# A change to a kernel

A Trainium2 kernel in raw Bass. Each change is traced through the code before it is run; then its result is given, and at the end why.

## The inputs

From the reference program:

~~~python
kernel_name = 'mk_decoder_postln_d1_seqx_r4_be1f2b'
~~~

The reference program's inputs, by name, type and shape:

~~~text
x: float32 [16, 128, 256]
ctx_1024: float32 [16, 128, 256]
L0_attn_Wq: float32 [256, 256]
L0_attn_bq: float32 [256]
L0_attn_Wk: float32 [256, 256]
L0_attn_bk: float32 [256]
L0_attn_Wv: float32 [256, 256]
L0_attn_bv: float32 [256]
L0_attn_Wo: float32 [256, 256]
L0_attn_bo: float32 [256]
L0_attn_ln_g: float32 [256]
L0_attn_ln_b: float32 [256]
L0_xattn_Wq: float32 [256, 256]
L0_xattn_bq: float32 [256]
L0_xattn_Wk: float32 [256, 256]
L0_xattn_bk: float32 [256]
L0_xattn_Wv: float32 [256, 256]
L0_xattn_bv: float32 [256]
L0_xattn_Wo: float32 [256, 256]
L0_xattn_bo: float32 [256]
L0_ffn_wg1: float32 [256, 64]
L0_ffn_bg1: float32 [64]
L0_ffn_wg2: float32 [64, 8]
L0_ffn_w_in: float32 [8, 256, 512]
L0_ffn_w_out: float32 [8, 512, 256]
~~~

## The kernel

This version passes the check below. Parts that the changes do not touch are left out, as marked.

~~~python
from contextlib import ExitStack
import numpy as np
import concourse.bass as bass
from concourse import mybir
f32 = mybir.dt.float32
f16 = mybir.dt.float16
bf16 = mybir.dt.bfloat16
ACT = mybir.ActivationFunctionType
ALU = mybir.AluOpType
AX = mybir.AxisListType
NB, S, D = 16, 128, 256
NH, DH = 16, 16
NE, HID, G = 8, 512, 64
P = 128
KC = D // P
HC = HID // P
WSCALE = 256.0
PSCALE = 64.0
EPS = 1e-5
GT = 2
EARLY = 10
EDGE = (0, EARLY, 14, NB)
NG = len(EDGE) - 1
HALVES = 2
TW = HALVES * P
UNITS = (2 * NB * S + NE * (P - 1)) // P
SMALL = NE + (UNITS - NE) % 2
BIG = (UNITS - SMALL) // HALVES
MAXT = BIG + SMALL
FULL = -(-(2 * S * EARLY - NE * (TW - 1)) // TW)
MID = -(-(2 * S * NB - NE * (TW - 1)) // TW)
NX = 7
AHEAD = MAXT - BIG
CAP = NB * S + TW
RW = D + 6
RB, RG, RI = D, D + 2, D + 4
SPARE = MAXT * TW
CQV, CK, CK2, CV2, NHL = 0, 512, 768, 1024, 1280
FO, FQ2, FO2, NFL = 0, 256, 512, 768
SO, SK2, SO2 = 768, 1280, 1792
RQV, RO, RV2, RO2, NROW = 0, 512, 768, 1024, 1280
VK, VK2, VQ2, VG, VB, NVEC = 0, 2, 4, 6, 8, 10
def decoder_layer(nc, x, ctx, wpack, rows, vecs, wg1, bg1, wg2, w_in, w_out, out):
    bkt = nc.dram_tensor("bkt", (NE * CAP + TW, RW), f32).ap()
    parts = nc.dram_tensor("parts", (SPARE + 2 * NB * S, D), f32).ap()
    es = ExitStack()
    with es:
        def sb(name, shape, dt=f32):
            return es.enter_context(nc.sbuf_tensor(name, shape, dt))
        def pair(name, shape, dt=f32):
            return [sb(f"{name}{i}", shape, dt) for i in range(2)]
        def sem(name):
            return es.enter_context(nc.semaphore(name))
        ident = sb("ident", [P, P])
        identb = sb("identb", [P, P], bf16)
        blockmask = sb("blockmask", [P, P])
        mask2 = sb("mask2", [P, 2])
        bq2m = sb("bq2m", [P, 2, KC])
        pick = sb("pick", [P, 4, P], bf16)
        onesq = sb("onesq", [P, 2, 32])
        mean = sb("mean", [P, P])
        neghalf = sb("neghalf", [P, NB])
        rowb = sb("rowb", [P, NROW])
        vec = sb("vec", [P, NVEC])
        bv2 = sb("bv2", [P, KC])
        weights = sb("weights", [P, 4096])
        wh = weights[:, 0:KC * NHL // 2].bitcast(f16).rearrange("p (k n) -> p k n", k=KC)
        wl = weights[:, KC * NHL // 2:KC * NHL].bitcast(f16).rearrange("p (k n) -> p k n", k=KC)
        wf = weights[:, KC * NHL:KC * (NHL + NFL)].rearrange("p (k n) -> p k n", k=KC)
        scratch = sb("scratch", [P, 4096])
        stage = scratch[:, 0:KC * NHL].rearrange("p (k n) -> p k n", k=KC)
        XC = pair("XC", [P, 2 * KC, P])
        XCTh = pair("XCTh", [P, 2 * KC, P], f16)
        XCTl = pair("XCTl", [P, 2 * KC, P], f16)
        XB = pair("XB", [P, D])
        QV = pair("QV", [P, 2 * D])
        qmax = pair("qmax", [P, NH])
        QS = pair("QS", [P, D])
        QE = pair("QE", [P, D])
        qsum = pair("qsum", [P, NH])
        qrec = pair("qrec", [P, NH])
        kmax = pair("kmax", [P, KC])
        knb = pair("knb", [P, KC])
        KE = pair("KE", [P, KC, P])
        ksum = pair("ksum", [P, KC])
        krec = pair("krec", [P, KC])
        QKT = pair("QKT", [P, 2 * KC, P])
        ST = pair("ST", [P, KC, P])
        OT = pair("OT", [P, KC, P])
        bst = [pair(f"bst{n}_", [P, 6]) for n in range(3)]
        mv = [pair(f"mv{n}_", [P, 2]) for n in range(3)]
        veps = [pair(f"veps{n}_", [P, 1]) for n in range(3)]
        rstd = [pair(f"rstd{n}_", [P, 1]) for n in range(3)]
        R = pair("R", [P, 2, D])
        R1, R2 = ([r[:, k, :] for r in R] for k in range(2))
        X1 = pair("X1", [P, D])
# ... lines 97 to 99 left out
        QM = pair("QM", [P, KC, 2, P])
        QMb = [t[:].bitcast(bf16)[:, :, :, 1:2 * P:2] for t in QM]
        K2b = [t[:].bitcast(bf16)[:, :, 1:2 * P:2] for t in K2]
        NM = pair("NM", [P, 4, 32], bf16)
        MT = pair("MT", [P, P], bf16)
        EW = sb("EW", [P, NE, 2, 2048], f16)
        LS = pair("LS", [P, KC, P])
        RS = pair("RS", [P, KC, P])
        NT = pair("NT", [P, 2, KC, P])
        O2T = [t[:, 0, :, :] for t in NT]
        REC = sb("REC", [P, NB, RW])
        X2T = pair("X2T", [P, KC, P])
        rows_all = sb("rows_all", [P, NB, D])
        EX = [rows_all[:, 8 * p:8 * p + 8, :].rearrange("q b d -> q (b d)")
              .rearrange("q (u j t) -> q u j t", u=4, j=4) for p in range(2)]
        TX = [rows_all[:].rearrange("p b d -> p (b d)")[:, HALVES * RW * k:HALVES * RW * (k + 1)]
              .rearrange("p (f w) -> p f w", f=HALVES) for k in range(NX)]
        XR = [scratch[:, EARLY * P + D * k:EARLY * P + D * (k + 1)] for k in range(3)] + [sb("XR3", [P, D])[:]]
# ... lines 118 to 122 left out
        GG = scratch[:, 0:EARLY // 2 * P].rearrange("g (m t) -> g m t", t=P)
        L = sb("L", [P, NB, NE])
        LE = sb("LE", [P, NB, NE])
# ... lines 126 to 130 left out
        LG = sb("LG", [P, EARLY, NE])
        PLC = sb("PLC", [P, EARLY + 1, NE])
# ... lines 133 to 141 left out
        before = sb("before", [P, P], f16)
# ... lines 143 to 158 left out
        origin = sb("origin", [P, NE + 1])
        at_row = sb("at_row", [P, NB, NE])
        spick = sb("spick", [P, 2, NB, NE])
        dest_f = sb("dest_f", [P, 2, NB])
        dest = sb("dest", [P, 2, NB], mybir.dt.int32)
        pad = sb("pad", [P, NE], mybir.dt.int32)
        spot = HALVES * RW * NX
        free = rows_all[:].rearrange("p b d -> p (b d)")[:, spot:]
        passed = free[:, 0:MAXT * (NE + 1)].rearrange("p (t e) -> p t e", e=NE + 1)
        gate = free[:, 216:216 + 4 * MAXT].rearrange("p (t v f) -> p t v f", v=2, f=HALVES)
        home = free[:, 312:312 + 2 * MAXT].bitcast(mybir.dt.int32).rearrange("p (t f) -> p t f", f=HALVES)
        passed0 = sb("passed0", [P, FULL, NE + 1])
        texp_f = sb("texp_f", [P, MAXT])
        down_f = sb("down_f", [P, MAXT])
        base_f = sb("base_f", [P, MAXT])
        texp = sb("texp", [P, MAXT], mybir.dt.int32)
        base = sb("base", [P, MAXT], mybir.dt.int32)
        mine = sb("mine", [P, HALVES, 2])
        picked = sb("picked", [P, 2, HALVES, 2])
        EW_v = EW[:].rearrange("q e l (p n) -> q e l p n", p=2)
        PT = [EW[:, 2 * k:2 * k + 2, :, :].rearrange("q e l n -> q (e l n)").bitcast(f32)
              .rearrange("q (b d) -> q b d", b=NB) for k in range(2)]
        EWF = [scratch[:, 2048 + 1024 * p:3072 + 1024 * p] for p in range(2)]
        TXh = [t[:].bitcast(f16).rearrange("p (c t) -> p c t", c=KC) for t in (QS[0], QS[1])]
        TXl = [t[:].bitcast(f16).rearrange("p (c t) -> p c t", c=KC) for t in (XB[0], XB[1])]
        HF = [scratch[:, 1024 * k:1024 * k + 1024].rearrange("p (h t) -> p h t", h=HC) for k in range(2)]
        HH = [t[:].bitcast(f16).rearrange("p (h t) -> p h t", h=HC) for t in QV]
        HL = [t[:].rearrange("p k d -> p (k d)").bitcast(f16).rearrange("p (h t) -> p h t", h=HC) for t in R]
        Y = [t[:].rearrange("p c t -> p (c t)").rearrange("p (f d) -> p f d", f=HALVES) for t in QKT]
        fst = sb("fst", [P, NB, 6])
        fmv = sb("fmv", [P, NB, 2])
        fnm = sb("fnm", [P, NB])
        fve = sb("fve", [P, NB])
        frs = sb("frs", [P, NB])
        bank = [es.enter_context(nc.psum_tensor(f"bank{i}", [P, 512], f32)) for i in range(8)]
        def chunks(t, n, w=P):
            return t[:, 0:n * w].rearrange("p (c w) -> p c w", c=n)
        s_w_ld = [sem(f"s_w_ld{q}") for q in range(3)]
        s_wo_ld, s_wo2_ld = sem("s_wo_ld"), sem("s_wo2_ld")
        s_rows_ld, s_vec_ld, s_g_ld, s_bv2_ld = sem("s_rows_ld"), sem("s_vec_ld"), sem("s_g_ld"), sem("s_bv2_ld")
        s_bo_ld, s_bo2_ld = sem("s_bo_ld"), sem("s_bo2_ld")
        s_cst, s_cstb = sem("s_cst"), sem("s_cstb")
        s_prep = sem("s_prep")
        s_bo_ps, s_bo_fold, s_bo2_ps, s_bo2_fold = sem("s_bo_ps"), sem("s_bo_fold"), sem("s_bo2_ps"), sem("s_bo2_fold")
        s_wo_fold, s_mean_ps, s_wo_mid = sem("s_wo_fold"), sem("s_mean_ps"), sem("s_wo_mid")
        s_wsp_h, s_wsp_l = sem("s_wsp_h"), sem("s_wsp_l")
        s_xld = [sem(f"s_xld{p}") for p in range(2)]
        s_cld = [sem(f"s_cld{p}") for p in range(2)]
        s_xcT, s_xcTh, s_xcTl, s_xb = sem("s_xcT"), sem("s_xcTh"), sem("s_xcTl"), sem("s_xb")
        s_qv_ps, s_k_ps, s_qv_sb, s_qmax = sem("s_qv_ps"), sem("s_k_ps"), sem("s_qv_sb"), sem("s_qmax")
        s_qs, s_qe, s_qsum, s_qrec, s_qn = sem("s_qs"), sem("s_qe"), sem("s_qsum"), sem("s_qrec"), sem("s_qn")
        s_km, s_knb, s_ke, s_krec = sem("s_km"), sem("s_knb"), sem("s_ke"), sem("s_krec")
        s_qk_ps, s_qkT, s_st_ps, s_st = sem("s_qk_ps"), sem("s_qkT"), sem("s_st_ps"), sem("s_st")
        s_o_ps, s_oT, s_ao_ps = sem("s_o_ps"), sem("s_oT"), sem("s_ao_ps")
        s_bs = [sem(f"s_bs{n}") for n in range(3)]
        s_mv = [sem(f"s_mv{n}") for n in range(3)]
        s_ve = [sem(f"s_ve{n}") for n in range(3)]
        s_rs = [sem(f"s_rs{n}") for n in range(3)]
        s_r1, s_x1, s_x1b, s_x1T, s_x1sb = sem("s_r1"), sem("s_x1"), sem("s_x1b"), sem("s_x1T"), sem("s_x1sb")
        s_kv_ps, s_k2, s_v2 = sem("s_kv_ps"), sem("s_k2"), sem("s_v2")
        s_q2_ps, s_qm0, s_qm1 = sem("s_q2_ps"), sem("s_qm0"), sem("s_qm1")
        s_nat, s_mx, s_mT_ps, s_mT = sem("s_nat"), sem("s_mx"), sem("s_mT_ps"), sem("s_mT")
        s_sc, s_ex, s_pv = sem("s_sc"), sem("s_ex"), sem("s_pv")
        s_ln, s_rec, s_nt, s_two, s_o2T = sem("s_ln"), sem("s_rec"), sem("s_nt"), sem("s_two"), sem("s_o2T")
        s_ao2, s_r2, s_x2, s_x2T, s_x2sb = sem("s_ao2"), sem("s_r2"), sem("s_x2"), sem("s_x2T"), sem("s_x2sb")
        s_gg, s_l_ps = sem("s_gg"), sem("s_l_ps")
        s_gh, s_gcp = sem("s_gh"), sem("s_gcp")
        s_ewld = [sem(f"s_ewld{q}") for q in range(2)]
        s_sel, s_cnt_ps, s_spare = sem("s_sel"), sem("s_cnt_ps"), sem("s_spare")
        s_lcp, s_pcp = sem("s_lcp"), sem("s_pcp")
        s_off, s_gap, s_le, s_second = sem("s_off"), sem("s_gap"), sem("s_le"), sem("s_second")
        s_rec_ok, s_dest, s_home = sem("s_rec_ok"), sem("s_dest"), sem("s_home")
        s_scat = [sem(f"s_scat{g}") for g in range(NG)]
        s_pad, s_padded = sem("s_pad"), sem("s_padded")
        s_tld = [sem(f"s_tld{k}") for k in range(NX)]
        s_tT, s_tTh, s_tTl = sem("s_tT"), sem("s_tTh"), sem("s_tTl")
        s_y, s_tables = sem("s_y"), sem("s_tables")
        s_yld = [sem(f"s_yld{g}") for g in range(NB // GT)]
        s_blank = sem("s_blank")
        s_ewh, s_ewl, s_up, s_hf = sem("s_ewh"), sem("s_ewl"), sem("s_up"), sem("s_hf")
        s_hh, s_hl, s_dn = sem("s_hh"), sem("s_hl"), sem("s_dn")
        s_put = [[sem(f"s_put{k}{f}") for f in range(HALVES)] for k in range(2)]
        s_fst, s_fve, s_frs = sem("s_fst"), sem("s_fve"), sem("s_frs")
        s_fy, s_outs = sem("s_fy"), sem("s_outs")
        s_fadd, s_fnm = sem("s_fadd"), sem("s_fnm")
        B_XC, B_QV, B_KK, B_QK, B_ST, B_O, B_S0, B_AO, B_X1, B_KV = 4, 0, 7, 0, 1, 3, 4, 6, 3, 2
        B_Q2, B_Q2B, B_MT, B_PV, B_AO2, B_X2, B_GH, B_BO2, B_FOLD = 5, 0, 5, 7, 1, 0, 6, 5, 6
        NAT_BANK, SC_BANK = (0, 7, 6, 5), (2, 1, 4, 3)
        LGP = [bank[(7, 5, 5)[g]][:, 0:(EDGE[g + 1] - EDGE[g]) * NE] for g in range(NG)]
        PLP = [bank[(6, 4, 4)[g]][:, 256:256 + (EDGE[g + 1] - EDGE[g] + 1) * NE] for g in range(NG)]
        def group(b):
            return sum(b >= e for e in EDGE[1:NG])
        def halves(t):
            return HALVES if t < BIG else 1
        def upto(t):
            return HALVES * min(t, BIG) + max(t - BIG, 0)
        def put_of(r, f):
            return len(range(r, MAXT if f == 0 else BIG, 2))
        def past(row, back):
            return not isinstance(row, int) or row >= back
        def split3(pe, dst, a_h, a_l, b_h, b_l, n=KC):
            for c in range(n):
                for i, (a, b) in enumerate(((a_h, b_h), (a_h, b_l), (a_l, b_h))):
                    last = pe.matmul(dst, a(c), b(c), start=(c == 0 and i == 0), stop=(c == n - 1 and i == 2))
            return last
        def one(word, emit):
            step, b = word.split(":")
            emit(step, int(b), int(b) % 2, int(b) // 2)
        def pipeline(head, order, emit, tail):
            steps = [(word[:-2], int(word[-1])) for word in order.split()]
            for word in head.split():
                one(word, emit)
            for i in range(3, NB - 1):
                for step, lag in steps:
                    if 0 <= i - lag < NB + 2 * (step in ("weights", "ewh", "ewl")):
                        emit(step, i - lag, (i - lag) % 2, (i - lag) // 2)
            for word in tail.split():
                one(word, emit)
        block = es.enter_context(nc.Block())
        @block.sync
        def _(sp):
            sp.dma_start(vec[:], vecs).then_inc(s_vec_ld, 16)
            sp.dma_start(stage[:, :, 0:512], wpack[:, :, 0:512]).then_inc(s_w_ld[0], 16)
            def load(half, p):
                sp.dma_start(XC[p][:, 0:KC, :].rearrange("p k d -> p (k d)"), x_v[half, p]).then_inc(s_xld[p], 16)
                sp.dma_start(XC[p][:, KC:2 * KC, :].rearrange("p k d -> p (k d)"), ctx_v[half, p]).then_inc(s_cld[p], 16)
            load(0, 0)
            sp.dma_start(stage[:, :, CK:CK + D], wpack[:, :, CK:CK + D]).then_inc(s_w_ld[1], 16)
            sp.dma_start(rowb[:, RQV:RQV + 2 * D], rows[RQV:RQV + 2 * D].partition_broadcast(P)).then_inc(s_rows_ld, 16)
            load(0, 1)
            sp.dma_start(wf[:, :, FO:FO + 2 * D], wpack[:, :, SO:SO + 2 * D]).then_inc(s_wo_ld, 16)
            sp.dma_start(rowb[:, RO:RO + D], rows[RO:RO + D].partition_broadcast(P)).then_inc(s_bo_ld, 16)
            sp.dma_start(stage[:, :, CK2:CK2 + 2 * D], wpack[:, :, SK2:SK2 + 2 * D]).then_inc(s_w_ld[2], 16)
            sp.dma_start(wf[:, :, FO2:FO2 + D], wpack[:, :, SO2:SO2 + D]).then_inc(s_wo2_ld, 16)
            sp.dma_start(bv2[:], rows[RV2:RV2 + D].rearrange("(k p) -> p k", p=P), allow_slow_non_contiguous=True).then_inc(s_bv2_ld, 16)
            sp.dma_start(rowb[:, RO2:RO2 + D], rows[RO2:RO2 + D].partition_broadcast(P)).then_inc(s_bo2_ld, 16)
            sp.dma_start(wg1_f[:], wg1).then_inc(s_g_ld, 16)
            sp.wait_ge(s_blank, 5)
            for q in range(2):
                sp.dma_start(bg1_c[G * q:G * q + G, :], bg1).then_inc(s_g_ld, 16)
                sp.dma_start(wg2_f[G * q:G * q + G, NE * q:NE * q + NE], wg2).then_inc(s_g_ld, 16)
            def rows_of(first, f=HALVES):
                return bkt[first, :].rearrange("(p f) w -> p f w", f=f)
            blanks = blank[:].unsqueeze(1).to_broadcast([P, HALVES, RW])
            sp.dma_start(rows_of(slice(NE * CAP, NE * CAP + TW)), blanks).then_inc(s_spare, 16)
            def emit(step, b, p, half):
                if step == "load" and past(b, 2):
                    sp.wait_ge(s_xcT, b - 1)
                    sp.wait_ge(s_xb, b - 1)
                    load(half, p)
                if step == "weights" and b >= 2:
                    if b >= 4:
                        sp.wait_ge(s_ewl, b - 3)
                    else:
                        sp.wait_ge(s_wsp_l, KC * 3)
                    sp.dma_start(EWF[p].rearrange("p (k n) -> p k n", k=(KC, HC)[p]), (w_in, w_out)[p][half - 1])\
                      .then_inc(s_ewld[p], 16)
            pipeline("load:2 weights:2",
                     "load/0 weights/0", emit, "load:15 weights:15 weights:16 weights:17")
            def tile_load(t):
                if t >= NX:
                    sp.wait_ge(s_y, upto(t - NX + 1))
                if t == BIG:
                    sp.wait_ge(s_tables, 4)
                n = halves(t)
                first = sp.value_load(base[0:1, t:t + 1], min_val=0, max_val=NE * CAP)
                sp.dma_start(TX[t % NX][:, 0:n, :], rows_of(bass.ds(first, n * P), n)).then_inc(s_tld[t % NX], 16)
            sp.wait_ge(s_spare, 16)
            sp.wait_ge(s_pv, 4 * NB)
            sp.wait_ge(s_tables, 1)
            sp.wait_ge(s_scat[0], 16 * 2 * EARLY)
            for t in range(FULL):
                tile_load(t)
            sp.wait_ge(s_tables, 2)
            for g in range(1, NG):
                sp.wait_ge(s_scat[g], 16 * 2 * (EDGE[g + 1] - EDGE[g]))
            for t in range(FULL, NX):
                tile_load(t)
            sp.wait_ge(s_pad, 1)
            for e in range(NE):
                behind = sp.value_load(pad[0:1, e:e + 1], min_val=0, max_val=NE * CAP - TW)
                sp.dma_start(bkt[bass.ds(behind, P), :], blank[:]).then_inc(s_padded, 16)
            for t in range(NX, MID):
                tile_load(t)
            sp.wait_ge(s_padded, 16 * NE)
            sp.wait_ge(s_tables, 3)
            for t in range(MID, MAXT):
                tile_load(t)
            for f in range(HALVES):
                for r in range(2):
                    sp.wait_ge(s_put[r][f], 16 * put_of(r, f))
            for g in range(NB // GT):
                sp.dma_start(PT[0][:, GT * g:GT * g + GT, :],
                             parts[SPARE:SPARE + NB * S].rearrange("(s b) d -> s b d", b=NB)[:, GT * g:GT * g + GT, :])\
                  .then_inc(s_yld[g], 16)
            for g in range(NB // GT):
                sp.wait_ge(s_fy, GT * (g + 1))
                sp.dma_start(out.rearrange("b p d -> (b p) d").rearrange("(s b) d -> s b d", b=NB)[:, GT * g:GT * g + GT, :],
                             rows_all[:, GT * g:GT * g + GT, :]).then_inc(s_outs, 16)
            sp.wait_ge(s_outs, 16 * (NB // GT))
        @block.gpsimd
        def _(pool):
            pool.memset(ident[:], 0.0).then_inc(s_cst, 1)
            pool.memset(identb[:], 0.0).then_inc(s_cst, 1)
            pool.memset(blockmask[:], 1.0).then_inc(s_cst, 1)
            pool.memset(pick[:], 0.0).then_inc(s_cst, 1)
            pool.memset(neghalf[:], -0.5).then_inc(s_cst, 1)
            pool.memset(mean[:], 1.0 / D).then_inc(s_cst, 1)
            pool.memset(onesq[:], 0.0).then_inc(s_cst, 1)
            for p in range(2):
                pool.memset(NM[p][:], 0.0).then_inc(s_cst, 1)
                pool.memset(V2[p][:], 0.0).then_inc(s_cst, 1)
            pool.wait_ge(s_cst, 11)
            for t in (ident, identb):
                pool.affine_select(out=t[:], in_=t[:], compare_op=ALU.not_equal, fill=1.0, base=0,
                                   pattern=[[-1, P]], channel_multiplier=1).then_inc(s_cstb, 1)
            bm = blockmask[:].rearrange("p (g d) -> p g d", g=8)
            pool.affine_select(out=bm, in_=bm, compare_op=ALU.is_ge, fill=0.0, base=0,
                               pattern=[[-DH, 8], [0, DH]], channel_multiplier=1).then_inc(s_cstb, 1)
            for q in range(2):
                pool.memset(onesq[:, q, DH * q:DH * q + DH], 1.0).then_inc(s_cstb, 1)
            pool.wait_ge(s_cstb, 5)
            pool.affine_select(out=bm, in_=bm, compare_op=ALU.is_ge, fill=0.0, base=DH - 1,
                               pattern=[[DH, 8], [0, DH]], channel_multiplier=-1).then_inc(s_cstb, 1)
            for q in range(4):
                pool.affine_select(out=pick[:], in_=pick[:], compare_op=ALU.not_equal, fill=1.0, base=-32 * q,
                                   pattern=[[-1, 4], [0, P]], channel_multiplier=1).then_inc(s_cstb, 1)
                pool.wait_ge(s_cstb, 7 + q)
            pool.memset(lower[:], 1.0).then_inc(s_cst, 1)
            pool.memset(before[:], 1.0).then_inc(s_cst, 1)
            pool.memset(ones[:], 1.0).then_inc(s_cst, 1)
            pool.memset(origin[:], float(NE * CAP)).then_inc(s_cst, 1)
            pool.memset(wg2_f[:], 0.0).then_inc(s_blank, 1)
            pool.memset(selh[:], 0.0).then_inc(s_blank, 1)
            pool.memset(blank[:, 0:RB], 0.0).then_inc(s_blank, 1)
            pool.memset(blank[:, RG:RW], 0.0).then_inc(s_blank, 1)
            pool.memset(blank[:, RB:RG], -1.0).then_inc(s_blank, 1)
            pool.iota(along_i[:], [[1, 32]], base=0, channel_multiplier=0).then_inc(s_cst, 1)
            pool.iota(ids_i[:], [[P, NB], [NB * S, 2]], base=SPARE, channel_multiplier=1).then_inc(s_cst, 1)
            pool.iota(spare_i[:], [[TW, MAXT], [P, HALVES]], base=0, channel_multiplier=1).then_inc(s_cst, 1)
            pool.wait_ge(s_cst, 18)
            pool.affine_select(out=before[:], in_=before[:], compare_op=ALU.is_ge, fill=0.0, base=-1,
                               pattern=[[1, P]], channel_multiplier=-1).then_inc(s_cstb, 1)
            pool.affine_select(out=lower[:], in_=lower[:], compare_op=ALU.is_ge, fill=0.0, base=-1,
                               pattern=[[1, NE], [-1, NE]], channel_multiplier=0).then_inc(s_cstb, 1)
            def power(n, p, b):
                pool.wait_ge(s_ve[n], b + 1)
                pool.tensor_tensor(rstd[n][p][:], veps[n][p][:], neghalf[:, 0:1], ALU.pow).then_inc(s_rs[n], 1)
            def norm(n, p, b, src, dst, signal):
                power(n, p, b)
                pool.wait_ge(s_cstb, 6)
                pool.wait_ge(s_rs[n], b + 1)
                pool.tensor_scalar(dst, src, mv[n][p][:, 0:1], rstd[n][p][:], ALU.subtract, ALU.mult).then_inc(signal, 1)
            def scatter(n):
                b, k = n // 2, n % 2
                pool.wait_ge(s_rec_ok, group(b) + 1)
                pool.wait_ge(s_dest, group(b) + 1)
                pool.nop(nofuse=True)
                pool.indirect_dma_start(bkt, bass.IndirectOffsetOnAxis(ap=dest[:, k, b:b + 1], axis=0), REC[:, b, :], None)\
                    .then_inc(s_scat[group(b)], 16)
            def emit(step, b, p, half):
                if step == "qs":
                    pool.wait_ge(s_qmax, b + 1)
                    if past(b, 2):
                        pool.wait_ge(s_qe, b - 1)
                    pool.tensor_tensor(QS[p][:].rearrange("p (h d) -> p h d", h=NH),
                                       QV[p][:, 0:D].rearrange("p (h d) -> p h d", h=NH),
                                       qmax[p][:].unsqueeze(2).to_broadcast([P, NH, DH]),
                                       ALU.subtract).then_inc(s_qs, 1)
                if step == "qn":
                    pool.wait_ge(s_qrec, b + 1)
                    pool.tensor_tensor(QE[p][:].rearrange("p (h d) -> p h d", h=NH),
                                       QE[p][:].rearrange("p (h d) -> p h d", h=NH),
                                       qrec[p][:].unsqueeze(2).to_broadcast([P, NH, DH]),
                                       ALU.mult).then_inc(s_qn, 1)
                if step == "xb":
                    pool.wait_ge(s_bo_fold, 1)
                    pool.wait_ge(s_xld[p], 8 * b + 16 - 8 * p)
                    if past(b, 2):
                        pool.wait_ge(s_r1, b - 1)
                    pool.tensor_tensor(XB[p][:], XC[p][:, 0:KC, :].rearrange("p k d -> p (k d)"), rowb[:, RO:RO + D], ALU.add)\
                        .then_inc(s_xb, 1)
                if step == "pw0":
                    if past(b, 2):
                        pool.wait_ge(s_r1, b - 1)
                    power(0, p, b)
                if step == "n1":
                    if past(b, 2):
                        pool.wait_ge(s_x1T, b - 1)
                        pool.wait_ge(s_x1b, b - 1)
                    norm(1, p, b, R1[p], X1[p][:], s_x1)
                if step == "x1b":
                    pool.wait_ge(s_bo2_fold, 1)
                    if past(b, 4):
                        pool.wait_ge(s_r2, b - 3)
                    if b == 0:
                        pool.wait_ge(s_wsp_l, 3 * KC)
                    pool.wait_ge(s_x1, b + 1)
                    pool.tensor_tensor(XR[b % 4], X1[p][:], rowb[:, RO2:RO2 + D], ALU.add)\
                        .then_inc(s_x1b, 1)
                if step == "nr":
                    pool.wait_ge(s_cstb, 6)
                    pool.wait_ge(s_nt, b + 1)
                    pool.tensor_scalar(NT[p][:, 1, :, :], NT[p][:, 1, :, :], -1.0, 2.0, ALU.mult, ALU.add).then_inc(s_two, 1)
                    pool.wait_ge(s_two, b + 1)
                    pool.tensor_tensor(O2T[p], O2T[p], NT[p][:, 1, :, :], ALU.mult).then_inc(s_o2T, 1)
                if step in ("pw1", "pw2"):
                    power(int(step[-1]), p, b)
                if step == "n2":
                    norm(2, p, b, R2[p], REC[:, b, 0:D], s_x2)
                if step == "sc":
                    scatter(b)
            pipeline("qs:0 xb:0 qn:0 qs:1 xb:1 qn:1 pw0:0 n1:0 qs:2 xb:2 x1b:0",
                     "pw0/2 qn/1 n1/2 xb/0 x1b/2 n2/5 nr/4 qs/0", emit,
                     "pw0:13 qn:14 n1:13 xb:15 x1b:13 n2:10 nr:11 qs:15 "
                     "pw0:14 qn:15 n1:14 x1b:14 n2:11 nr:12 pw0:15 "
                     "pw1:15 sc:0 sc:1 sc:2 sc:3 x1b:15 sc:4 sc:5 pw2:12 sc:6 sc:7 sc:8 sc:9 sc:10 sc:11 pw2:13 sc:12 sc:13 sc:14 sc:15 sc:16 "
                     "pw2:14 sc:17 sc:18 sc:19 pw2:15 "
                     "sc:20 sc:21 sc:22 sc:23 sc:24 sc:25 sc:26 sc:27 sc:28 sc:29 sc:30 sc:31")
            def put(t):
                pool.wait_ge(s_home, t + 1)
                for f in range(halves(t)):
                    pool.wait_ge(s_y, upto(t) + f + 1)
                    pool.nop(nofuse=True)
                    pool.indirect_dma_start(parts, bass.IndirectOffsetOnAxis(ap=home[:, t, f:f + 1], axis=0),
                                            Y[t % 2][:, f, :], None).then_inc(s_put[t % 2][f], 16)
            for t in range(MAXT):
                put(t)
            def sum_of_choices(g):
                rows = slice(GT * g, GT * g + GT)
                pool.wait_ge(s_yld[g], 32)
                pool.tensor_tensor(rows_all[:, rows, :], PT[0][:, rows, :], PT[1][:, rows, :], ALU.add).then_inc(s_fadd, 1)
# ... lines 491 to 497 left out
        def _(act):
            act.preload_act_table_set("natural_log_exp_and_others")
            def weights_high(q):
                cols = (slice(0, 512), slice(512, 768), slice(768, 1280))[q]
                act.wait_ge(s_w_ld[q], 16)
                act.activation(wh[:, :, cols], stage[:, :, cols], ACT.Copy, scale=PSCALE).then_inc(s_wsp_h, 1)
            weights_high(0)
            def gate_hidden(lo, hi):
                at = lo % EARLY // 2
                pairs = GG[:, at:at + (hi - lo) // 2, :]
                act.wait_ge(s_gcp, hi // 2)
                act.wait_ge(s_g_ld, 80)
                act.activation(pairs, pairs, ACT.Gelu,
                               bias=bg1_c[:], scale=2.0).then_inc(s_gg, 1)
            def copy(dst, src, signal, scale=1.0):
                act.activation(dst, src, ACT.Copy, scale=scale).then_inc(signal, 1)
            def tile_high(t):
                act.wait_ge(s_tT, t + 1)
                if t >= 2:
                    act.wait_ge(s_up, t - 1)
                n = halves(t) * P
                copy(TXh[t % 2][:, :, 0:n], chunks(bank[7 - t % 2], KC, n), s_tTh)
            def emit(step, b, p, half):
# ... lines 521 to 604 left out
                if step == "gelu":
                    gate_hidden(EDGE[b], EDGE[b + 1])
                if step == "back":
                    act.preload_act_table_set("natural_log_exp_and_others")
                if step == "exps":
                    act.wait_ge(s_off, b + 1)
                    rows = slice(EDGE[b], EDGE[b + 1])
                    act.activation(LE[:, rows, :], L[:, rows, :], ACT.Exp).then_inc(s_le, 1)
                if step == "second":
                    act.wait_ge(s_gap, b + 1)
                    rows = slice(EDGE[b], EDGE[b + 1])
                    act.activation(second[:, rows], gap[:, rows], ACT.Exp).then_inc(s_second, 1)
                if step == "lcp":
# ... lines 618 to 629 left out
                if step == "gcp" and b % 2:
                    act.wait_ge(s_gh, half + 1)
                    if b >= EARLY:
                        act.wait_ge(s_l_ps, 1)
                    copy(GG[:, half % (EARLY // 2), :], bank[B_GH][:, 0:P], s_gcp)
                if step == "ewh" and b >= 2:
                    act.wait_ge(s_ewld[p], 8 * b - 8 * p)
# ... lines 637 to 649 left out
            def hidden(t):
                act.wait_ge(s_up, t + 1)
                if t >= 2:
                    act.wait_ge(s_hl, upto(t - 1))
                    act.wait_ge(s_dn, t - 1)
                n = halves(t)
                hc = HC // n
                for g in range(n):
                    for dst, signal in ((HF, s_hf), (HH, s_hh)):
                        act.activation(dst[t % 2][:, hc * g:hc * g + hc, 0:n * P], chunks(bank[2 * (t % 2) + g], hc, n * P),
                                       ACT.Gelu, scale=2.0 / WSCALE).then_inc(signal, 1)
# ... lines 661 to 681 left out
        def _(dve):
            chain = [0]
            def small(op):
                chain[0] += 1
                op.then_inc(s_prep, 1)
                dve.wait_ge(s_prep, chain[0])
            def weights_low(q):
                dve.wait_ge(s_wsp_h, q + 1)
                cols = (slice(0, 512), slice(512, 768), slice(768, 1280))[q]
                for c in range(KC):
                    dve.scalar_tensor_tensor(wl[:, c, cols], stage[:, c, cols], PSCALE, wh[:, c, cols],
                                             ALU.mult, ALU.subtract).then_inc(s_wsp_l, 1)
            weights_low(0)
            def bo_fold():
                dve.wait_ge(s_bo_ld, 16)
                dve.wait_ge(s_bo_ps, 1)
                dve.tensor_tensor(rowb[:, RO:RO + D], bank[B_AO][:, 0:D], rowb[:, RO:RO + D], ALU.add)\
                   .then_inc(s_bo_fold, 1)
            def wo_middle():
                dve.wait_ge(s_mean_ps, 1)
                for c in range(KC):
                    dve.tensor_tensor(wf[:, c, FO:FO + D], wf[:, c, FO:FO + D], bank[B_AO][:, D:2 * D], ALU.subtract)\
                       .then_inc(s_wo_mid, 1)
            def masks():
                dve.wait_ge(s_cstb, 6)
                small(dve.tensor_reduce(mask2[:], blockmask[:, 0:P:DH].rearrange("p (a q) -> p q a", q=2), AX.X, ALU.add))
                for q in range(2):
                    small(dve.tensor_scalar(bq2m[:, q, :], vec[:, VQ2:VQ2 + KC], mask2[:, q:q + 1], None, ALU.mult))
            def constants():
                dve.wait_ge(s_cstb, 12)
                small(dve.tensor_copy(along[:], along_i[:]))
                small(dve.tensor_scalar(steps[:], along[:], float(TW), None, ALU.mult))
                small(dve.tensor_scalar(ecap[:], along[:, 0:NE], float(CAP), None, ALU.mult))
                small(dve.tensor_scalar(down8[:], along[:, 0:NE], -1.0, float(NE), ALU.mult, ALU.add))
                small(dve.tensor_copy(spare_f[:], spare_i[:]))
                small(dve.tensor_copy(REC[:, :, RI:RI + 2], ids_i[:]))
            def stats(n, p, b, src):
                if past(b, 2):
                    dve.wait_ge((s_rs[0], s_x1, s_x2)[n], b - 1)
                dve.bn_stats(bst[n][p][:], src).then_inc(s_bs[n], 1)
                dve.wait_ge(s_cstb, 6)
                dve.wait_ge(s_bs[n], b + 1)
                dve.bn_aggr(mv[n][p][:], bst[n][p][:]).then_inc(s_mv[n], 1)
                dve.wait_ge(s_mv[n], b + 1)
                grow = (1.0, 1.0, 4.0)[n]
                dve.tensor_scalar(veps[n][p][:], mv[n][p][:, 1:2], grow, grow * EPS, ALU.mult, ALU.add).then_inc(s_ve[n], 1)
            groups = [slice(EDGE[g], EDGE[g + 1]) for g in range(NG)]
            def wide(t):
                return t.unsqueeze(2).to_broadcast([P, t.shape[1], NE])
            def choice(g, k):
                rows = groups[g]
                n = rows.stop - rows.start
# ... lines 734 to 739 left out
                left = logits if k == 0 else rest[:, rows, :]
                mark = REC[:, rows, RB + k]
                small(dve.tensor_reduce(highest[:, k, rows], left, AX.X, ALU.max))
                small(dve.tensor_tensor(score[:, rows, :], left, wide(highest[:, k, rows]), ALU.is_equal))
# ... lines 744 to 753 left out
            def first_gate(g):
                rows = groups[g]
                dve.wait_ge(s_le, g + 1)
                small(dve.tensor_reduce(lsum[:, rows], LE[:, rows, :], AX.X, ALU.add))
                small(dve.reciprocal(lrec[:, rows], lsum[:, rows]))
                small(dve.tensor_scalar(REC[:, rows, RG], lrec[:, rows], 1.0 / WSCALE, None, ALU.mult))
            def second_gate(g):
                rows = groups[g]
                dve.wait_ge(s_second, g + 1)
                dve.tensor_tensor(REC[:, rows, RG + 1], second[:, rows], REC[:, rows, RG], ALU.mult).then_inc(s_rec_ok, 1)
            def destinations(g):
                rows = groups[g]
# ... lines 766 to 775 left out
                small(dve.tensor_reduce(dest_f[:, :, rows], spick[:, :, rows, :], AX.X, ALU.add))
                dve.tensor_copy(dest[:, :, rows], dest_f[:, :, rows]).then_inc(s_dest, 1)
                if g == NG - 1:
                    small(dve.tensor_copy(total[:], place[:, n, :]))
                    dve.tensor_tensor(pad[:], total[:], ecap[:], ALU.add).then_inc(s_pad, 1)
            def over_steps(sizes, first, op):
                small(dve.tensor_tensor(over[:], sizes.unsqueeze(2).to_broadcast([P, NE, NE]),
                                        steps[:, first:first + NE].unsqueeze(1).to_broadcast([P, NE, NE]), op))
                small(dve.tensor_reduce(ntile[:], over[:], AX.X, ALU.add))
            def starts(first):
                small(dve.tensor_tensor(ahead[:], lower[:], ntile[:].unsqueeze(1).to_broadcast([P, NE, NE]), ALU.mult))
                small(dve.tensor_reduce(start[:], ahead[:], AX.X, ALU.add))
                if first:
                    small(dve.tensor_scalar(start[:], start[:], float(first), None, ALU.add))
            def tables_experts(lo, hi, n, hit):
                small(dve.tensor_tensor(end[:], start[:], ntile[:], ALU.add))
                small(dve.tensor_tensor(hit[:, :, 0:NE], end[:].unsqueeze(1).to_broadcast([P, n, NE]),
                                        along[:, lo:hi].unsqueeze(2).to_broadcast([P, n, NE]), ALU.is_le))
                small(dve.tensor_reduce(texp_f[:, lo:hi], hit[:, :, 0:NE], AX.X, ALU.add))
                small(dve.tensor_scalar(down_f[:, lo:hi], texp_f[:, lo:hi], -1.0, float(NE), ALU.mult, ALU.add))
                small(dve.tensor_scalar(texp[:, lo:hi], texp_f[:, lo:hi], float(NE - 1), None, ALU.min))
            def tables(lo, hi, part=None):
                n = hi - lo
                hit = passed[:, lo:hi, :] if lo else passed0[:]
# ... lines 800 to 812 left out
                small(dve.scalar_tensor_tensor(base_f[:, lo:hi], along[:, lo:hi], float(rows), base_f[:, lo:hi],
                                               ALU.mult, ALU.add))
                dve.tensor_scalar(base[:, lo:hi], base_f[:, lo:hi], float(NE * CAP), None, ALU.min).then_inc(s_tables, 1)
            def full_tiles(part):
                if part == 0:
                    over_steps(PLC[:, EARLY, :], 1, ALU.is_ge)
                    starts(0)
                    return
                if part == 1:
                    tables(0, FULL)
                    return
                small(dve.tensor_scalar(room[:], start[:], -1.0, float(FULL), ALU.mult, ALU.add))
                small(dve.tensor_scalar(room[:], room[:], 0.0, None, ALU.max))
                small(dve.tensor_tensor(used[:], room[:], ntile[:], ALU.min))
            def whole_tiles(part):
                if part == 0:
                    over_steps(total[:], 1, ALU.is_ge)
                    small(dve.tensor_tensor(ntile[:], ntile[:], used[:], ALU.subtract))
                    starts(FULL)
                if part == 1:
                    tables(FULL, MID, 0)
                if part == 2:
                    tables(FULL, MID, 1)
            def big_tiles(part):
                if part == 0:
                    small(dve.tensor_scalar(room[:], start[:], -1.0, float(MID), ALU.mult, ALU.add))
                    small(dve.tensor_scalar(room[:], room[:], 0.0, None, ALU.max))
                    small(dve.tensor_tensor(room[:], room[:], ntile[:], ALU.min))
                    small(dve.tensor_tensor(used[:], used[:], room[:], ALU.add))
                    over_steps(total[:], 0, ALU.is_gt)
                if part == 1:
                    small(dve.tensor_copy(odd[:], ntile[:]))
                    small(dve.tensor_scalar(total[:], total[:], float(P), None, ALU.subtract))
                    over_steps(total[:], 0, ALU.is_gt)
                    small(dve.tensor_tensor(odd[:], odd[:], ntile[:], ALU.add))
                    small(dve.tensor_tensor(ntile[:], ntile[:], used[:], ALU.subtract))
                if part == 2:
                    starts(MID)
                    small(dve.tensor_scalar(start[:], start[:], float(BIG), None, ALU.min))
                    small(dve.tensor_scalar(room[:], start[:], -1.0, float(BIG), ALU.mult, ALU.add))
                    small(dve.tensor_tensor(ntile[:], ntile[:], room[:], ALU.min))
# ... lines 854 to 858 left out
            def small_tiles(part):
                if part == 0:
                    small(dve.tensor_copy(used[:], big[:]))
                    small(dve.scalar_tensor_tensor(ntile[:], big[:], -2.0, odd[:], ALU.mult, ALU.add))
                    starts(BIG)
                if part == 1:
                    tables(BIG, MAXT, 0)
                if part == 2:
                    tables(BIG, MAXT, 1)
            def tables_of_round(t):
                if t < 5:
                    big_tiles(t)
                elif t < 8:
                    small_tiles(t - 5)
            def tile_low(t):
                dve.wait_ge(s_tTh, t + 1)
                if t >= 2:
                    dve.wait_ge(s_up, t - 1)
                n = halves(t) * P
                dve.tensor_tensor(TXl[t % 2][:, :, 0:n], chunks(bank[7 - t % 2], KC, n), TXh[t % 2][:, :, 0:n], ALU.subtract)\
                   .then_inc(s_tTl, 1)
            def whose(t):
                n = halves(t)
                rows = TX[t % NX][:, 0:n, :]
                small(dve.tensor_scalar(mine[:, 0:n, :], rows[:, :, RB:RB + 2], down_f[:, t:t + 1], None, ALU.is_equal))
                small(dve.tensor_tensor(picked[:, :, 0:n, :], rows[:, :, RG:RG + 4].rearrange("p f (v k) -> p v f k", v=2),
                                        mine[:, 0:n, :].unsqueeze(1).to_broadcast([P, 2, n, 2]), ALU.mult))
                small(dve.tensor_reduce(gate[:, t, :, 0:n], picked[:, :, 0:n, :], AX.X, ALU.add))
                dve.tensor_tensor(home[:, t, 0:n], gate[:, t, 1, 0:n], spare_f[:, t, 0:n], ALU.max).then_inc(s_home, 1)
            def emit(step, b, p, half):
# ... lines 889 to 1012 left out
                if step == "n2":
                    dve.wait_ge(s_rs[2], b + 1)
                    dve.wait_ge(s_x2, b)
                    dve.tensor_scalar(REC[:, b, 0:D], R2[p], mv[2][p][:, 0:1], rstd[2][p][:], ALU.subtract, ALU.mult).then_inc(s_x2, 1)
                if step in ("choice1", "choice2"):
                    choice(b, int(step[-1]) - 1)
                if step == "gate1":
                    first_gate(b)
                if step == "gate2":
                    second_gate(b)
                if step == "dest":
                    destinations(b)
                if step == "full":
# ... lines 1026 to 1030 left out
            pipeline("XCTl:0 wl:1 consts:0 qvsb:0 qmax:0 kmax:0 bofold:0 XCTl:1 wl:2 qsum:0 krec:0 qvsb:1 qmax:1 kmax:1 womid:0 masks:0 STm:0 qsum:1 krec:1 s0:0 R1:0 s1:0 XCTl:2 STm:1 qvsb:2 qmax:2 kmax:2 qsum:2 krec:2 s0:1 R1:1 s1:1 QM1:0",
# ... lines 1032 to 1034 left out
                     "qsum:15 s1:14 krec:15 "
                     "mx0:13 mx1:13 mx2:13 mx3:13 choice1:0 choice2:0 R2:11 s2:11 ewl:14 STm:15 O2T:12 gate1:0 s0:15 dest:0 gate2:0 "
                     "QM1:14 R1:15 s1:15 "
                     "mx0:14 n1:15 mx1:14 mx2:14 mx3:14 R2:12 s2:12 O2T:13 nr:13 QM1:15 full:0 n2:12 mx0:15 mx1:15 mx2:15 "
                     "mx3:15 R2:13 s2:13 full:1 O2T:14 nr:14 full:2 n2:13 ewl:15 ewl:16 R2:14 s2:14 ewl:17 O2T:15 nr:15 R2:15 s2:15 n2:14 "
                     "choice1:1 n2:15 choice2:1 gate1:1 dest:1 gate2:1 low:0 "
                     "choice1:2 choice2:2 gate1:2 dest:2 gate2:2 whose:0 low:1 whose:1")
            def hidden_low(t):
                n = halves(t)
                hc = HC // n
                for g in range(n):
                    part = slice(hc * g, hc * g + hc)
                    dve.wait_ge(s_hf, upto(t) + g + 1)
                    dve.wait_ge(s_hh, upto(t) + g + 1)
                    if t >= 2:
                        dve.wait_ge(s_dn, t - 1)
                    dve.tensor_tensor(HL[t % 2][:, part, 0:n * P], HF[t % 2][:, part, 0:n * P], HH[t % 2][:, part, 0:n * P],
                                      ALU.subtract).then_inc(s_hl, 1)
            def gated(t):
                dve.wait_ge(s_dn, t + 1)
                for f in range(halves(t)):
                    if t >= 2:
                        dve.wait_ge(s_put[t % 2][f], 16 * (t // 2))
                    dve.scalar_tensor_tensor(Y[t % 2][:, f, :], bank[4 + t % 2][:, f * D:(f + 1) * D],
                                             gate[:, t, 0, f:f + 1], TX[t % NX][:, f, 0:D],
                                             ALU.mult, ALU.add).then_inc(s_y, 1)
# ... lines 1061 to 1084 left out
            def shift_rows(g):
                rows = slice(GT * g, GT * g + GT)
                dve.wait_ge(s_frs, g + 1)
                dve.scalar_tensor_tensor(fnm[:, rows], fmv[:, rows, 0], -1.0, frs[:, rows], ALU.mult, ALU.mult)\
                   .then_inc(s_fnm, 1)
            for g in range(NB // GT):
# ... lines 1091 to 1101 left out
                dve.wait_ge(s_fst, 2 * GT * (g + 1))
                dve.tensor_scalar(fve[:, rows], fmv[:, rows, 1], EPS, None, ALU.add).then_inc(s_fve, 1)
                if g >= 1:
                    shift_rows(g - 1)
            shift_rows(NB // GT - 1)
        @block.tensor
        def _(pe):
            def w(t, col, width):
                return lambda c: t[:, c, col:col + width]
            def feature_major(dst, col, th, tl):
                for f in range(KC):
                    last = split3(pe, dst[:, f * P:(f + 1) * P],
                                  w(wh, col + f * P, P), w(wl, col + f * P, P),
                                  lambda c: th[:, c, :], lambda c: tl[:, c, :])
                return last
            def token_major(dst, col, width, th, tl):
                return split3(pe, dst, lambda c: th[:, c, :], lambda c: tl[:, c, :],
                              w(wh, col, width), w(wl, col, width))
            def full(dst, a, b):
                for c in range(KC):
                    last = pe.matmul(dst, a(c), b(c), start=(c == 0), stop=(c == KC - 1))
                return last
            def turn(dst, src, n):
                for c in range(n):
                    last = pe.transpose(dst[:, c * P:(c + 1) * P], src(c), ident[:])
                return last
            def through(signal, each, part, at):
                if isinstance(at, int):
                    at = min(at, NB - 1)
                    if at < 0:
                        return
                pe.wait_ge(signal, each * at + part)
            def gated_through(at):
                pairs = (min(at, NB - 1) + 1) // 2
                if pairs >= 1:
                    pe.wait_ge(s_gcp, pairs)
            def gate_logits(lo, hi, signal):
                g = group(lo)
                at = EDGE[g]
                ps = LGP[g]
                for b in range(lo, hi, 2):
                    last = pe.matmul(ps[:, (b - at) * NE:(b - at + 2) * NE], GG[:, b % EARLY // 2, :], wg2_f[:],
                                     start=True, stop=True)
                if signal:
                    last.then_inc(s_l_ps, 1)
            def count(dst, b, n, start, stop):
                return pe.matmul(dst.rearrange("p (r e) -> p r e", e=NE), ones[:], selh[:, b, :].unsqueeze(1).to_broadcast([P, n, NE]),
                                 start=start, stop=stop)
            def counts(g):
                lo, hi = EDGE[g], EDGE[g + 1]
                n = hi - lo + 1
                pe.wait_ge(s_sel, g + 1)
                pe.matmul(PLP[g], before[:], selh[:, lo:hi + 1, :].rearrange("p b e -> p (b e)"), start=(g == 0), stop=False)
                for b in range(lo, hi):
                    last = count(PLP[g][:, (b + 1 - lo) * NE:n * NE], b, hi - b, False, b == hi - 1)
                last.then_inc(s_cnt_ps, 1)
            def counts_of_earlier(g):
                pe.wait_ge(s_sel, g)
                pe.wait_ge(s_dest, g)
                for b in range(EDGE[g]):
                    count(PLP[g], b, EDGE[g + 1] - EDGE[g] + 1, b == 0, False)
            def rows32(u):
                return slice(32 * u, 32 * u + 32)
            def tile_turn(t):
                pe.wait_ge(s_tld[t % NX], 16 * (t // NX + 1))
                if t >= 2:
                    pe.wait_ge(s_tTl, t - 1)
                n = halves(t)
                for f in range(n):
                    for c in range(KC):
                        last = pe.transpose(bank[7 - t % 2][:, (c * n + f) * P:(c * n + f + 1) * P],
                                            TX[t % NX][:, f, c * P:(c + 1) * P], ident[:])
                last.then_inc(s_tT, 1)
            def expert_of(t):
                if t in (FULL, MID):
                    pe.wait_ge(s_tables, 2 + (FULL, MID).index(t))
                if t >= BIG:
                    pe.wait_ge(s_tables, 4)
                return pe.value_load(texp[0:1, t:t + 1], min_val=0, max_val=NE - 1)
# ... lines 1181 to 1194 left out
            def down(t, e):
                loaded = None
                n = halves(t)
                pe.wait_ge(s_hl, upto(t + 1))
# ... lines 1199 to 1215 left out
            def emit(step, b, p, half):
# ... lines 1217 to 1309 left out
                if step == "ao":
# ... lines 1311 to 1313 left out
                    gated_through(b - 5)
                    if b - 5 == EARLY:
                        pe.wait_ge(s_pcp, 1)
                    if counted:
# ... lines 1318 to 1423 left out
                if step == "x2T":
                    pe.wait_ge(s_x2, b + 1)
                    through(s_qkT, 1, 1, b + 5)
                    if counted:
# ... lines 1428 to 1430 left out
                        through(s_x2sb, 1, 1, b - 1)
                    turn(bank[B_X2], lambda c: REC[:, b, c * P:(c + 1) * P], KC).then_inc(s_x2T, 1)
                if step == "gh" and b % 2:
                    if b == 1:
# ... lines 1435 to 1444 left out
                if step == "lg":
# ... lines 1446 to 1448 left out
                    if b >= 1:
                        pe.wait_ge(s_sel, b)
                    gate_logits(EDGE[b], EDGE[b + 1], True)
                if step == "cnt":
                    if b == 0:
                        pe.wait_ge(s_gcp, EARLY // 2)
                    counts(b)
                if step == "turn":
# ... lines 1457 to 1488 left out
def kernel(**inputs):
# ... lines 1490 to 1492 left out
    def chunked(m):
        return m.reshape(-1, P, m.shape[-1]).transpose(1, 0, 2)
    order = ["attn_Wq", "attn_Wv", "attn_Wk", "attn_Wo", "xattn_Wq", "xattn_Wk", "xattn_Wv", "xattn_Wo"]
    wpack = chunked(np.concatenate([a["L0_" + n].T for n in order], axis=1))
    rows = np.concatenate([a["L0_" + n] for n in ("attn_bq", "attn_bv", "attn_bo", "xattn_bv", "xattn_bo")])
    vecs = np.concatenate([a["L0_" + n].reshape(KC, P).T
                           for n in ("attn_bk", "xattn_bk", "xattn_bq", "attn_ln_g", "attn_ln_b")], axis=1)
    arrays = {
        "x": a["x"],
# ... lines 1502 to 1513 left out
    args = [nc.dram_tensor(k, v.shape, mybir.dt.from_np(v.dtype), kind="ExternalInput").ap()
            for k, v in arrays.items()]
    out = nc.dram_tensor("out", (NB, S, D), f32, kind="ExternalOutput").ap()
# ... lines 1517 to 1520 left out
~~~

## The check

Each version is built for the chip and then run in the instruction-level simulator with its race detector on. The run must end, and the outputs must be finite and agree with the reference within bounds. A version can fail by a data race, a semaphore race, a deadlock, NaN or inf, wrong values, a read of memory that it has not written, or a refusal by the build. The simulator fills memory that was never written with NaN and refuses most reads of bytes that still belong to an earlier tile.

## Change 1, to the kernel above

~~~diff
--- before.py
+++ after.py
@@ -21,6 +21,7 @@
 EARLY = 10
 EDGE = (0, EARLY, 14, NB)
 NG = len(EDGE) - 1
+FLYING = 2
 HALVES = 2
 TW = HALVES * P
 UNITS = (2 * NB * S + NE * (P - 1)) // P
@@ -228,7 +229,7 @@
         s_lcp, s_pcp = sem("s_lcp"), sem("s_pcp")
         s_off, s_gap, s_le, s_second = sem("s_off"), sem("s_gap"), sem("s_le"), sem("s_second")
         s_rec_ok, s_dest, s_home = sem("s_rec_ok"), sem("s_dest"), sem("s_home")
-        s_scat = [sem(f"s_scat{g}") for g in range(NG)]
+        s_scat = [[sem(f"s_scat{g}{q}") for q in range(FLYING)] for g in range(NG)]
         s_pad, s_padded = sem("s_pad"), sem("s_padded")
         s_tld = [sem(f"s_tld{k}") for k in range(NX)]
         s_tT, s_tTh, s_tTl = sem("s_tT"), sem("s_tTh"), sem("s_tTl")
@@ -323,15 +324,18 @@
                 n = halves(t)
                 first = sp.value_load(base[0:1, t:t + 1], min_val=0, max_val=NE * CAP)
                 sp.dma_start(TX[t % NX][:, 0:n, :], rows_of(bass.ds(first, n * P), n)).then_inc(s_tld[t % NX], 16)
+            def scattered(g):
+                for q in range(FLYING):
+                    sp.wait_ge(s_scat[g][q], 16 * 2 * (EDGE[g + 1] - EDGE[g]) // FLYING)
             sp.wait_ge(s_spare, 16)
             sp.wait_ge(s_pv, 4 * NB)
             sp.wait_ge(s_tables, 1)
-            sp.wait_ge(s_scat[0], 16 * 2 * EARLY)
+            scattered(0)
             for t in range(FULL):
                 tile_load(t)
             sp.wait_ge(s_tables, 2)
             for g in range(1, NG):
-                sp.wait_ge(s_scat[g], 16 * 2 * (EDGE[g + 1] - EDGE[g]))
+                scattered(g)
             for t in range(FULL, NX):
                 tile_load(t)
             sp.wait_ge(s_pad, 1)
@@ -411,11 +415,15 @@
                 pool.tensor_scalar(dst, src, mv[n][p][:, 0:1], rstd[n][p][:], ALU.subtract, ALU.mult).then_inc(signal, 1)
             def scatter(n):
                 b, k = n // 2, n % 2
+                landed = s_scat[group(b)][n % FLYING]
                 pool.wait_ge(s_rec_ok, group(b) + 1)
                 pool.wait_ge(s_dest, group(b) + 1)
+                earlier = (n - 2 * EDGE[group(b)]) // FLYING
+                if earlier >= 1:
+                    pool.wait_ge(landed, 16 * earlier)
                 pool.nop(nofuse=True)
                 pool.indirect_dma_start(bkt, bass.IndirectOffsetOnAxis(ap=dest[:, k, b:b + 1], axis=0), REC[:, b, :], None)\
-                    .then_inc(s_scat[group(b)], 16)
+                    .then_inc(landed, 16)
             def emit(step, b, p, half):
                 if step == "qs":
                     pool.wait_ge(s_qmax, b + 1)
~~~

### Trace

1. The hunks, in order.
- Hunk 1 adds the constant `FLYING = 2`.
- Hunk 2 turns `s_scat` from one semaphore per group into a list of two per group, so three semaphores become six.
- Hunk 3 adds the helper `scattered(g)` on the sync queue. It replaces the waits on `s_scat[0]` and `s_scat[g]` with two waits per group.
- Hunk 4 makes `scatter(n)` pick `landed = s_scat[group(b)][n % FLYING]`, wait for `16 * earlier` on it when `earlier >= 1`, and increment it instead of the group's semaphore.
- No SBUF buffer, PSUM bank, shape or address changes.

2. Names and semaphore space. `FLYING` is defined at module level before its uses. The names are `s_scat00` to `s_scat21`, all distinct. Counting the printed `sem(...)` calls gives 153 before the change, among them 3 for `s_scat`, 7 for `s_tld`, 8 for `s_yld` and 4 for `s_put`. After it there are 156. The Trainium skill's overview gives 256 hardware semaphores per NeuronCore. The three extra ones leave 100 numbers for anything the block itself takes, so this closes.

3. Does `scatter` always receive an integer? It is called as `scatter(b)` under `step == "sc"`. In the pool's strings the words `sc:0` to `sc:31` stand only in the tail, which goes through `one`, where `int(b)` is taken. The steady order string of the pool has no `sc`. Indexing a Python list with `n % FLYING` therefore works.

4. Group 0 by hand. `EDGE = (0, 10, 14, 16)`, so b = 0..9 gives n = 0..19.
- n = 0: q = 0, earlier = 0, no wait; `s_scat00` rises to 16 on landing.
- n = 1: q = 1, earlier = 1 // 2 = 0, no wait; `s_scat01` rises to 16.
- n = 2: q = 0, earlier = 1, wait for 16 on `s_scat00`. Only n = 0 has been issued on it, so 16 means n = 0 landed in full.
- n = 11: q = 1, earlier = 5, wait for 80. Earlier odd scatters are 1, 3, 5, 7, 9, five of them, 80 in total.
- n = 19: q = 1, earlier = 9, wait for 144. Odd scatters 1 to 17 are nine, 144.
After the last one each semaphore stands at 160.

5. Groups 1 and 2 by hand. The base `2 * EDGE[group(b)]` is 20 and then 28, both even, so parity restarts with q = 0 at each group's first n.
- n = 20, 21: b = 10, group 1, earlier = 0, no wait. n = 22 and 23: earlier = 1, wait 16. n = 27: earlier = 7 // 2 = 3, wait 48 after 21, 23, 25. The final value is 64 each.
- n = 28, 29: b = 14, group 2, earlier = 0. n = 30, 31: earlier = 1, wait 16. The final value is 32 each.

6. The consumer side. `16 * 2 * (EDGE[g + 1] - EDGE[g]) // FLYING` evaluates left to right: 320 // 2 = 160, 128 // 2 = 64, 64 // 2 = 32. All three match the final values of steps 4 and 5 for both q. An excess would have hung the sync queue and a shortfall would have let `tile_load` read rows of `bkt` still being written. Neither occurs.

7. Could two DMAs in flight share one semaphore, so that a wait is met by a mixture of increments? The Trainium skill's DMA page warns that intermediate values do not say which transfer landed, and that a wait can pass on the next DMA's early increments. Here the wait at `16 * earlier` precedes the issue of the next scatter on that semaphore, and equals everything issued on it so far. At most one scatter per semaphore is in flight. The sync-side wait is for the complete total. This closes.

8. Can the new wait block the pool queue for ever? The increments awaited come from DMAs already issued earlier on the same queue, whose own waits on `s_rec_ok` and `s_dest` had passed. Descriptors are generated before the later wait executes, and the transfers need nothing from later pool instructions. The tail interleaves `x1b:15`, `pw2:12`, `pw2:13`, `pw2:14` and `pw2:15` between scatters; these are delayed by some transfers but no more. The transfers do not depend on `R2`, `n2` or `x2` of later b, because a group's `s_rec_ok` and `s_dest` are already met. No cycle forms. VectorE can delay descriptor writing through the shared SBUF port, but only for the length of one instruction.

9. Do the wait and the indirect DMA stay in a safe order? The new `pool.wait_ge(landed, ...)` stands before `pool.nop(nofuse=True)`, like the two older waits, so the DMA follows all three in program order on the issuing queue. The operands `dest[:, k, b:b + 1]` and `REC[:, b, :]` are untouched and still guarded by `s_dest` and `s_rec_ok`.

10. Do the lost or moved waits expose `bkt`? Before: loads for t < `FULL` waited for group 0, and later loads for groups 1 and 2. Now `scattered(0)` stands at the same place and `scattered(g)` runs for g = 1, 2 before `tile_load(FULL)`. The pads from `blank` come after both, so they stay ordered after every scatter. Scatters of group 1 may run beside the loads of the first `FULL` tiles, exactly in the windows allowed earlier; the new waits only delay scatters, and those tiles come from full tiles of group 0 counts in `full_tiles`, whose rows lie below later destinations. Part of `tables` and `destinations` is left out; the edit moves none of it.

11. Weighing. The riskiest new access is the split wait before the first tile load. It is closed by `sp.wait_ge(s_scat[g][q], 16 * 2 * (EDGE[g + 1] - EDGE[g]) // FLYING)`, whose values 160, 64 and 32 match the increments. The throttling wait is closed by `earlier` counting exactly the prior scatters of that parity. No fault was found in the printed lines; the forecast is that the version passes.

Verdict before the run: it passes the check (chance of passing: 95 in 100).

### Result

The version passed the check. It also gave the right result on a Trainium2 chip.

## Why change 1 passed

A near version failed with a semaphore race:

~~~text
SemaphoreRace: Pool (I-1208) waits for semaphore $209 s_scat0 >= 16, which can be met by Pool (I-1198) (incremented it to 16) and also by Pool (I-1204) (incremented it to 32): on hardware the wait may pass after either.
~~~

From that version to this one:

~~~diff
--- before.py
+++ after.py
@@ -22,5 +22,5 @@
 EDGE = (0, EARLY, 14, NB)
 NG = len(EDGE) - 1
-FLYING = (2, 3, 3)
+FLYING = 2
 HALVES = 2
 TW = HALVES * P
@@ -230,5 +230,5 @@
         s_off, s_gap, s_le, s_second = sem("s_off"), sem("s_gap"), sem("s_le"), sem("s_second")
         s_rec_ok, s_dest, s_home = sem("s_rec_ok"), sem("s_dest"), sem("s_home")
-        s_scat = [sem(f"s_scat{g}") for g in range(NG)]
+        s_scat = [[sem(f"s_scat{g}{q}") for q in range(FLYING)] for g in range(NG)]
         s_pad, s_padded = sem("s_pad"), sem("s_padded")
         s_tld = [sem(f"s_tld{k}") for k in range(NX)]
@@ -325,13 +325,16 @@
                 first = sp.value_load(base[0:1, t:t + 1], min_val=0, max_val=NE * CAP)
                 sp.dma_start(TX[t % NX][:, 0:n, :], rows_of(bass.ds(first, n * P), n)).then_inc(s_tld[t % NX], 16)
+            def scattered(g):
+                for q in range(FLYING):
+                    sp.wait_ge(s_scat[g][q], 16 * 2 * (EDGE[g + 1] - EDGE[g]) // FLYING)
             sp.wait_ge(s_spare, 16)
             sp.wait_ge(s_pv, 4 * NB)
             sp.wait_ge(s_tables, 1)
-            sp.wait_ge(s_scat[0], 16 * 2 * EARLY)
+            scattered(0)
             for t in range(FULL):
                 tile_load(t)
             sp.wait_ge(s_tables, 2)
             for g in range(1, NG):
-                sp.wait_ge(s_scat[g], 16 * 2 * (EDGE[g + 1] - EDGE[g]))
+                scattered(g)
             for t in range(FULL, NX):
                 tile_load(t)
@@ -412,14 +415,14 @@
                 pool.tensor_scalar(dst, src, mv[n][p][:, 0:1], rstd[n][p][:], ALU.subtract, ALU.mult).then_inc(signal, 1)
             def scatter(n):
-                b, choice = n // 2, n % 2
+                b, k = n // 2, n % 2
+                landed = s_scat[group(b)][n % FLYING]
                 pool.wait_ge(s_rec_ok, group(b) + 1)
                 pool.wait_ge(s_dest, group(b) + 1)
-                flying = FLYING[group(b)]
-                k = n - 2 * EDGE[group(b)]
-                if k >= flying:
-                    pool.wait_ge(s_scat[group(b)], 16 * (k - flying + 1))
+                earlier = (n - 2 * EDGE[group(b)]) // FLYING
+                if earlier >= 1:
+                    pool.wait_ge(landed, 16 * earlier)
                 pool.nop(nofuse=True)
-                pool.indirect_dma_start(bkt, bass.IndirectOffsetOnAxis(ap=dest[:, choice, b:b + 1], axis=0), REC[:, b, :], None)\
-                    .then_inc(s_scat[group(b)], 16)
+                pool.indirect_dma_start(bkt, bass.IndirectOffsetOnAxis(ap=dest[:, k, b:b + 1], axis=0), REC[:, b, :], None)\
+                    .then_inc(landed, 16)
             def emit(step, b, p, half):
                 if step == "qs":
~~~

The riskiest spot is the throttle in `scatter(n)`, a wait below the full total on a semaphore that DMAs still in flight increment. The line that keeps it right is `landed = s_scat[group(b)][n % FLYING]` together with `pool.wait_ge(landed, 16 * earlier)`. Before each scatter the wait covers every earlier scatter on that same semaphore, so one scatter per semaphore is in flight. In group 0, n = 2 waits for 16 on `s_scat00`, which only n = 0 has raised; n = 1 raises `s_scat01`.

The near version kept one semaphore per group and waited `16 * (k - flying + 1)`. At k = 2, with `flying` 2, that is `s_scat0 >= 16` with two scatters outstanding. The message says I-1198 or I-1204 can meet it; these are likely n = 0 and n = 1, and I-1208 the wait of n = 2.

The rule comes from the message, and the Trainium skill's DMA page agrees: two DMAs in flight on one semaphore can fill the count between them, so where a wait counts only some of the DMAs in flight, each in-flight slot needs its own.

On the sync queue, `scattered(g)` waits for complete totals, 160, 64 and 32 per semaphore, which equal the increments issued.

The trace in hindsight. Step 7 decided it, on the counts of steps 4 and 5. The values there recount correctly: 16, 80 and 144 in group 0; 48 in group 1; 16 in group 2; totals 160, 64 and 32. The 153 and 156 semaphores of step 2 also recount.

Step 11 ranks the sync-side split wait as the riskiest access, while the near version failed at the throttle in `scatter(n)`. The margin in step 2 is less roomy than it reads: `s_scat0` is the 110th printed semaphore and the message numbers it $209, so with consecutive numbering the 156th would likely be $255, the last of 256. The pass settles that they fit.

Step 10's claim about rows "below later destinations" rests on partly left-out `tables` and `destinations`; step 8's timing of descriptor generation is a guess, not needed for its conclusion.

To carry over. When a change limits DMAs in flight by waiting for a partial count, check that every increment the wait does not count is ordered after the wait or after the increments it counts, and that the consumer waits for every semaphore's full total.
